# A change to a kernel

A Trainium2 kernel in raw Bass. Each change is traced through the code before it is run; then its result is given, and at the end why.

## The inputs

From the reference program:

~~~python
kernel_name = 'mk_adj_ffn_d2_adj_r2_b4b8c9'
~~~

The reference program's inputs, by name, type and shape:

~~~text
x: float32 [4096, 256]
adj: float32 [4096, 4096]
L0_gnn_W: float32 [256, 256]
L0_gnn_b: float32 [256]
L0_ffn_Wg: float32 [256, 8]
L0_ffn_bg: float32 [8]
L0_ffn_W1: float32 [8, 256, 1024]
L0_ffn_b1: float32 [8, 1024]
L0_ffn_W2: float32 [8, 1024, 256]
L0_ffn_b2: float32 [8, 256]
L1_gnn_W: float32 [256, 256]
L1_gnn_b: float32 [256]
~~~

## The kernel

This version passes the check below. Parts that the changes do not touch are left out, as marked.

~~~python
import concourse.bass as bass
from concourse import mybir
P = 128
T = 4096
NT = T // P
D = 256
DC = D // P
F = 1024
FC = F // P
E = 8
G = 8
NG = NT // G
SWEEP = 1024
NS = T // SWEEP
OT = SWEEP // P
# ... lines 16 to 22 stand in the diff
SR = SLOT // P
MAX_SLOTS = (2 * T + E * (SLOT - 1)) // SLOT
MAX_PAIRS = (MAX_SLOTS + 1) // 2
BLOCKS = 2 * MAX_PAIRS * SR
WS = 64.0
YS = 256.0
EPS = 1e-5
F32 = mybir.dt.float32
F16 = mybir.dt.float16
# ... lines 32 to 35 left out
AX = mybir.AxisListType.X
ds = bass.ds
UNITS = 2 * E * DC
W2_UNIT0 = E * DC
# ... lines 40 to 46 left out
FLAG = 1.875
SUM_SCALE = 0.25
SUM2_SCALE = 1.0 / 512
W0C = D + 2 + E
class Steps:
    def __init__(self, eng, sem, base=0):
        self.eng, self.sem, self.base, self.n = eng, sem, base, 0
    def did(self, ins):
        ins.then_inc(self.sem, 1)
        self.n += 1
    def wait(self):
        self.eng.wait_ge(self.sem, self.base + self.n)
    def link(self, ins):
        self.did(ins)
        self.wait()
def program(nc, x, adjT, W0, b0, Wg, bg, W1, b1t, W2, b2, WL, bL, identity, upper, out):
    ln_rows = nc.dram_tensor("ln_rows", [T + P, ROW], F32, kind="Internal").ap()
    x_rows = nc.dram_tensor("x_rows", [T + P, D], F32, kind="Internal").ap()
    end = nc.sbuf_usable_end - 32
    bottom = -(-nc.sbuf_base // 64) * 64
    X_AT = (end - NT * D * 4) // 64 * 64
    W_AT = X_AT + NT * D * 4 - UNITS * 2 * 1024 * 2
    size = {F32: 4, F16: 2, I32: 4, I16: 2}
    class Region:
        def __init__(self, at, top):
            self.at, self.top = at, top
        def __call__(self, name, shape, dt):
            n = size[dt]
            for k in shape[1:]:
                n *= k
            t = nc.alloc_sbuf_tensor_at(name, shape, dt, offset=self.at)
            self.at += -(-n // 64) * 64
            assert self.at <= self.top, (name, self.at, self.top)
            return t
    keep = Region(bottom, W_AT)
    ident = keep("ident", [P, P], F32)
    ident16 = keep("ident16", [P, P], F16)
    before = keep("before", [P, P], F32)
# ... lines 85 to 87 left out
    zeros16 = keep("zeros16", [P, P], F16)
    bL_all = keep("bL_all", [P, D], F32)
    bg_all = keep("bg_all", [P, E], F32)
    w0s = keep("w0s", [P, 2, DC, W0C], F16)
    wLs = keep("wLs", [P, 2, DC, D], F16)
# ... lines 93 to 95 left out
    val_i = keep("val_i", [P, NT], I32)
    val = keep("val", [P, NT], F32)
# ... lines 98 to 105 left out
    stats = keep("stats", [P, G, 6], F32)
    mv = keep("mv", [P, G, 2], F32)
    carry = keep("carry", [P, 2], F32)
    ve = keep("ve", [P, G], F32)
    std = keep("std", [P, G], F32)
    rstd = keep("rstd", [P, G], F32)
    nt1 = keep("nt1", [P, G], F32)
    nt2 = keep("nt2", [P, G], F32)
    degp = keep("degp", [P, NS, NT], F32)
    rdeg = keep("rdeg", [P, NT], F32)
    dinv = keep("dinv", [P, NT], F32)
# ... lines 117 to 121 left out
    WORK_AT = keep.at
    x_sb = Region(X_AT, end)("x_sb", [P, NT, D], F32)
    experts = Region(W_AT, end)("experts", [P, UNITS, 2, 1024], F16)
    work = Region(WORK_AT, W_AT)
    agg = work("agg", [P, NT, D], F32)
    AFTER_AGG = work.at
    HALF_UNIT = 512
    w1_flat = experts[:, 0:W2_UNIT0, :, :].rearrange("p u h (k f) -> p (u h k) f", f=HALF_UNIT)
    def w1_part(half, h):
        return w1_flat[:, ds(half * 2 + h, 1), :].rearrange("p a f -> p (a f)")
# ... lines 132 to 137 stand in the diff
    def sem(name):
        if name not in sems:
            sems[name] = nc.alloc_semaphore(name)
        return sems[name]
    def tile_stats(v, st, b, row):
# ... lines 143 to 175 stand in the diff
            for left, right in ((hi, 0), (lo, 0), (hi, 1)):
                last = pe.matmul(dst, left[:, c, cols], w[:, right, c, 0:width], start=(k == 0), stop=(k == 3 * DC - 1))
                k += 1
        return last
    def flags_of(tile):
        return tile.bitcast(F16).rearrange("p (i two) -> p i two", two=2)[:, :, 1]
    w = Region(W_AT + W2_UNIT0 * 4096, X_AT)
    feat0 = w("feat0", [P, NT, 2, D], F16)
    w = Region(X_AT, end)
    adj_f = [w(f"adj_f{b}", [P, SWEEP], F32) for b in range(RING)]
    adj_0 = [flags_of(adj_f[b][:, :]) for b in range(RING)]
# ... lines 187 to 228 left out
    row = w("row", [P, 2, NT], F32)
# ... lines 230 to 256 left out
    adj_v = adjT.rearrange("(j p) i -> j p i", p=P)
    W1_unit = W1.rearrange("e (c p) f -> (e c) p f", p=P)
    mine = lambda s: pb[4 * (s % 2):4 * (s % 2) + 4]
    other = lambda s: pb[4 * ((s + 1) % 2):4 * ((s + 1) % 2) + 4]
# ... lines 261 to 264 left out
    for s, at in ((0, range(5, 30, 8)), (1, range(4, 30, 5)), (2, range(4, 30, 5))):
# ... lines 266 to 282 left out
    XT_FROM, ROWS_OUT_AT, ROWS_OUT_LAST = 14, 4, 20
    PIECES = ((0, 2), (2, 6), (8, 8), (16, 8), (24, 8))
    with nc.Block() as block:
        @block.sync
        def _(sp):
            def load_unit(u):
                sp.wait_ge(sem("unit_lo"), u + 1)
                sp.dma_start(unit_f[u % 2][:, :], W1_unit[u]).then_inc(sem(f"unit_loaded{u % 2}"), 16)
            for s in range(NS):
                for j in range(NT):
                    sp.wait_ge(sem("adj_used"), s * NT + j + 1)
                    sp.wait_ge(sem("deg_ready"), s * NT + j + 1)
                    sp.dma_start(adj_f[j % RING][:, :], adj_v[j, :, s * SWEEP:(s + 1) * SWEEP]).then_inc(sem(f"adj_full{j % RING}"), 16)
# ... lines 296 to 462 left out
            def low_sums(s):
                for k in range(4):
                    ib, c = k // DC, k % DC
                    v.wait_ge(sem("sum_hi_ready"), s * 4 + k + 1)
                    v.scalar_tensor_tensor(out=sum_lo[:, c, ib * HALF_SWEEP:(ib + 1) * HALF_SWEEP], in0=mine(s)[k][:, :],
                                           scalar=SUM_SCALE, in1=sum_hi[:, c, ib * HALF_SWEEP:(ib + 1) * HALF_SWEEP],
                                           op0=ALU.mult, op1=ALU.subtract).then_inc(sem("sum_lo_ready"), 1)
# ... lines 470 to 839 left out
        def _(pe):
            pe.sem_inc(sem("adj_used"), RING)
            def tile_sums(s, j):
                pe.wait_ge(sem(f"adj_full{j % RING}"), (s * (NT // RING) + j // RING) * 16 + 16)
                if s == 0:
                    pe.wait_ge(sem("hid_lo_ready"), j + 1 + 2)
                for h in range(2):
                    for c in range(DC):
                        for ib in range(IB):
                            last = pe.matmul(mine(s)[ib * DC + c][:, :], feat0[:, j, h, c * P:(c + 1) * P],
                                             adj_0[j % RING][:, ib * HALF_SWEEP:(ib + 1) * HALF_SWEEP],
                                             start=(j == 0 and h == 0), stop=(j == NT - 1 and h == 1))
                last.then_inc(sem("adj_used"), 1)
            def rows_out(n, bank):
                k = n % OT
                project(pe, bank[:, 0:W0C], sum_hi, sum_lo, slice(k * P, (k + 1) * P), w0s, W0C).then_inc(sem("agg_ps_ready"), 1)
            def transpose_row(n):
# ... lines 857 to 863 left out
                last.then_inc(sem("xT_ps_ready"), 1)
            def gate_row(n):
# ... lines 866 to 873 left out
                last.then_inc(sem("xT_used"), 1)
            def weight_work(j):
                if j == 10:
# ... lines 877 to 879 left out
                    last.then_inc(sem("wg_sum_ready"), 1)
                if j == 16:
                    pe.wait_ge(sem("b0_loaded"), 16)
                    pe.wait_ge(sem("wgc_ready"), 1)
                    for kc in range(DC):
                        for c in range(DC):
                            last = pe.transpose(pb[7][:, kc * D + c * P:kc * D + (c + 1) * P], w_f[:, 0, c, kc * P:(kc + 1) * P], ident[:, :])
                    last.then_inc(sem("w0T_ps_ready"), 1)
                if j == 28:
                    pe.wait_ge(sem("w0T_ready"), 1)
                    for c in range(DC):
                        for kc in range(DC):
                            last = pe.matmul(pb[7][:, c * E:(c + 1) * E], w0T[:, kc, c * P:(c + 1) * P], wgc[:, kc, :],
                                             start=(kc == 0), stop=(kc == DC - 1))
                    last.then_inc(sem("w0g_ps_ready"), 1)
# ... lines 895 to 909 left out
            for s in range(1, NS):
# ... lines 911 to 913 left out
                else:
                    pe.wait_ge(sem("agg_taken"), (s - 1) * OT + 4)
                at = ROWS_OUT_LAST if s == NS - 1 else ROWS_OUT_AT
# ... lines 917 to 929 left out
            pe.wait_ge(sem("x1_ready"), (NS - 1) * OT)
            for k in range(OT):
                pe.wait_ge(sem("sum_lo_ready"), (NS - 1) * 4 + k // 4 * DC + DC)
# ... lines 933 to 935 left out
            pe.wait_ge(sem("tail_taken"), OT)
# ... lines 937 to 941 left out
            pe.matmul(pb[1][:, 0:NT * E], ones16[:, :], chosen[1], start=False, stop=True).then_inc(sem("ranks_ready"), 1)
# ... lines 943 to 952 left out
    act_h = [w(f"act_h{i}", [P, 2, FC, SLOT], F16) for i in range(2)]
# ... lines 954 to 958 left out
    y_f = w("y_f", [P, SR, D], F32)
    b2_all = w("b2_all", [P, E, D], F32)
    UH = 1024 // D
    with nc.Block() as block:
        @block.sync
# ... lines 964 to 969 stand in the diff
            more = pool.value_load(table[0:1, MORE_PAIRS:MORE_PAIRS + 1], min_val=T // SLOT - 1, max_val=MAX_PAIRS - 1)
            def gather(i, indices, at):
                for r in range(SR):
                    pool.indirect_dma_start(rows[i][:, r, :], None, ln_rows[:, :],
                                            bass.IndirectOffsetOnAxis(ap=indices[:, at + r:at + r + 1], axis=0)
                                            ).then_inc(sem(f"rows_loaded{i}"), 16)
            def add_rows(i, r):
                pool.indirect_dma_start(x_rows[:, :], bass.IndirectOffsetOnAxis(ap=token[i][:, r:r + 1], axis=0),
                                        y[i][:, r, :], None, compute_op=ALU.add).then_inc(sem("landed"), 16)
            def landed_until(s, r):
                pool.wait_ge(sem("landed"), (s * SR + r) * 16 + 16)
                pool.sem_inc(sem("waited"), 1)
            def take_tokens(s, i):
                pool.tensor_copy(token[i][:, :], tokens[:, ds(s * SR, (AHEAD + 1) * SR)]).then_inc(sem("token_ready"), 1)
                pool.wait_ge(sem("token_ready"), s + 1 + 1)
            def scaled(s):
                pool.wait_ge(sem("y_scaled"), (s + 2) * SR)
                pool.sem_inc(sem("waited"), 1)
# ... lines 988 to 998 left out
            with pool.Fori(0, more) as pr:
                for k in range(2):
# ... lines 1001 to 1005 left out
                    pool.sem_inc(sem("waited"), 1)
# ... lines 1007 to 1012 left out
                    pool.sem_inc(sem("y_free"), 1)
# ... lines 1014 to 1024 left out
            pool.sem_inc(sem("slots_done"), 1)
        @block.tensor
        def _(pe):
            pe.sem_inc(sem("rT_ps_ready"), 1)
            pe.sem_inc(sem("y_ps_ready"), 2)
            more = pe.value_load(table[0:1, MORE_PAIRS:MORE_PAIRS + 1], min_val=T // SLOT - 1, max_val=MAX_PAIRS - 1)
            def transposes(i):
                dst = pb[i][:, :].bitcast(F16).rearrange("p (h c n) -> p h c n", h=2, c=DC)
                for h in range(2):
                    for c in range(DC):
                        for r in range(SR):
                            last = pe.transpose(dst[:, h, c, r * P:(r + 1) * P],
                                                rows[i][:, r, 0:D].bitcast(F16)[:, h * D + c * P:h * D + (c + 1) * P], ident16[:, :])
                last.then_inc(sem("rT_ps_ready"), 1)
            def expert_of(s):
                return pe.value_load(table[0:1, ds(s, 1)], min_val=0, max_val=E - 1)
            def first_layer(s, i):
                e = expert_of(s)
                pe.wait_ge(sem("rT_ready"), s + 1 + 1)
                for q in range(FQ):
# ... lines 1045 to 1054 left out
                    last.then_inc(sem("act_ps_ready"), 1)
# ... lines 1056 to 1059 left out
            def second_layer(s, i):
                e = expert_of(s)
                pe.wait_ge(sem("y_taken"), s + 1 + 1)
                pe.wait_ge(sem("w2_parts"), e * 2 + 2)
# ... lines 1064 to 1073 left out
                last.then_inc(sem("y_ps_ready"), 1)
# ... lines 1075 to 1089 left out
        def _(a):
            a.sem_inc(sem("act_f_ready"), FQ)
            a.activation(warm[:, :], std[:, :], ACT.Gelu)
            more = a.value_load(table[0:1, MORE_PAIRS:MORE_PAIRS + 1], min_val=T // SLOT - 1, max_val=MAX_PAIRS - 1)
            with a.Fori(0, more + 1) as pr:
                for i in range(2):
                    s = pr * 2 + i
                    e = a.value_load(table[0:1, ds(s, 1)], min_val=0, max_val=E - 1)
                    for q in range(FQ):
                        a.wait_ge(sem("act_ps_ready"), s * FQ + q + 1)
                        a.wait_ge(sem("act_h_ready"), s * FQ + q + 1)
                        for k in range(2):
                            last = a.activation(act_f[q][:, k, :], pb[2 + q][:, k * SLOT:(k + 1) * SLOT], ACT.Gelu,
                                                bias=b1_sb[:, ds(e * FC + (2 * q + k), 1)], scale=1.0 / WS)
                        last.then_inc(sem("act_f_ready"), 1)
        @block.vector
        def _(v):
            v.sem_inc(sem("rT_ready"), 1)
            v.sem_inc(sem("act_h_ready"), FQ)
            v.sem_inc(sem("y_taken"), 2)
            v.sem_inc(sem("y_scaled"), SR)
# ... lines 1111 to 1129 left out
            def split_late(k):
                v.wait_ge(sem("late_hi"), k + 1)
                v.scalar_tensor_tensor(out=experts[:, LATE_UNIT0 + k, 1, :], in0=late_stage[k][:, :], scalar=WS,
                                       in1=experts[:, LATE_UNIT0 + k, 0, :], op0=ALU.mult, op1=ALU.subtract
                                       ).then_inc(sem("w2_parts"), 1)
            def take_y(s, i):
# ... lines 1136 to 1139 left out
                for r in range(SR):
                    last = v.scalar_tensor_tensor(out=y_f[:, r, :], in0=pb[6 + r][:, 0:D], scalar=1.0 / WS,
                                                  in1=b2_all[:, ds(e, 1), :].rearrange("p a d -> p (a d)"),
                                                  op0=ALU.mult, op1=ALU.add)
                last.then_inc(sem("y_taken"), 1)
# ... lines 1145 to 1149 left out
            v.sem_inc(sem("w2_parts"), LATE_UNIT0 - W2_UNIT0)
# ... lines 1151 to 1156 left out
            with v.Fori(0, more) as pr:
                for k in range(2):
                    s = pr * 2 + (k + 1)
                    split_hidden(s, (k + 1) % 2)
                    next_rows(s + 1, k)
                    take_y(s - 1, k)
# ... lines 1163 to 1184 stand in the diff
    hot = w("hot", [P, G, 3 * 16], F32)
    top = w("top", [P, G, 3], F32)
    idx = w("idx", [P, G, 3], F32)
    idx_i = w("idx_i", [P, G, 3], I32)
    val = w("val", [P, G], F32)
    val_i = w("val_i", [P, G], I32)
    sh_i = w("sh_i", [P, 2, G], I32)
    sh_f = w("sh_f", [P, 2, G], F32)
    flag = w("flag", [P, G, 3], F32)
    act2 = w("act2", [P, 2, G], F32)
    res = w("res", [P, G], F32)
    res_i = w("res_i", [P, G], I32)
    nib_i = w("nib_i", [P, G, 2], I32)
# ... lines 1198 to 1252 stand in the diff
                v.tensor_scalar(root_in[:, :], cnt[:, :], 1e-30, None, ALU.max).then_inc(sem("cnt_ready"), 1)
                v.wait_ge(sem("cnt_root"), 1)
                st.link(v.reciprocal(dinv[:, :], root[:, :]))
                st.link(v.tensor_tensor(square[:, :], dinv[:, :], dinv[:, :], ALU.mult))
                st.link(v.tensor_tensor(root[:, :], square[:, :], root_in[:, :], ALU.mult))
                st.link(v.tensor_scalar(square[:, :], root[:, :], -0.5, 1.5, ALU.mult, ALU.add))
                st.link(v.tensor_tensor(root[:, :], square[:, :], dinv[:, :], ALU.mult))
                st.link(v.scalar_tensor_tensor(out=dinv[:, :], in0=cnt[:, :], scalar=0.0, in1=root[:, :],
# ... lines 1261 to 1454 stand in the diff
    from concourse.bass_utils import run_bass_kernel_spmd
    arrays = {
        "x": np.asarray(x),
        "adjT": np.asarray(adj).T,
        "W0": np.asarray(L0_gnn_W), "b0": np.asarray(L0_gnn_b),
        "Wg": np.asarray(L0_ffn_Wg), "bg": np.asarray(L0_ffn_bg),
# ... lines 1461 to 1463 left out
        "WL": np.asarray(L1_gnn_W).T, "bL": np.asarray(L1_gnn_b),
# ... lines 1465 to 1474 left out
~~~

## The check

Each version is built for the chip and then run in the instruction-level simulator with its race detector on. The run must end, and the outputs must be finite and agree with the reference within bounds. A version can fail by a data race, a semaphore race, a deadlock, NaN or inf, wrong values, a read of memory that it has not written, or a refusal by the build. The simulator fills memory that was never written with NaN and refuses most reads of bytes that still belong to an earlier tile. The race detector takes semaphore waits and drains, with what follows from them, as order. Queue order serves between TensorE's matmuls and transposes, except in the row-tile case below; on another engine it does not order a compute instruction's write after an earlier compute instruction's read, whatever the distance. It also counts as data races, when nothing orders them, two engines on one PSUM bank and 32-partition quadrant, reads included; two matmuls from different row tiles of one tiling mode into one bank and quadrant; and two Pool instructions in which different Q7 cores both read or both write the same 16 partitions, the cores being counted from each operand's start partition. A wait on an engine's compute instruction covers its earlier compute instructions. Most reads of SBUF or PSUM bytes last written under another tensor's name are refused, padding included.

## Change 1, to the kernel above

~~~diff
--- before.py
+++ after.py
@@ -16,7 +16,7 @@
 RING = 8
 NJG = NT // RING
 RING2 = 16
-NJG2 = NT // RING2
+EARLY = 4
 HALF_SWEEP = 512
 IB = SWEEP // HALF_SWEEP
 SLOT = 256
@@ -132,6 +132,7 @@
     stage = [Region(X_AT + 16384 + k * 4096, end)(f"stage{k}", [P, 1024], F32) for k in range(MIDDLE_RING)]
     late_stage = [Region(W_AT - 16384 + k * 4096, W_AT)(f"late_stage{k}", [P, 1024], F32) for k in range(UNITS - LATE_UNIT0)]
     LATE_AT = W_AT - 16384
+    adj_early = [Region(LATE_AT + k * 4096, W_AT)(f"adj_early{k}", [P, SWEEP], F32) for k in range(EARLY)]
     W2_u = W2.rearrange("e (h f p) d -> (e h) p f d", p=P, f=FC // 2)
     pb = [nc.alloc_psum_tensor(f"bank{i}", [P, 512], F32) for i in range(8)]
     sems = {}
@@ -143,33 +144,9 @@
         st.wait()
         st.did(v.memset(carry[:, 0:1], 0.0))
         st.did(v.bn_stats(stats[:, b, :], row))
-    def norm_stats(v, st, tile, tag, turn):
-        if tile is not None:
-            st.did(v.memset(carry[:, 0:1], 0.0))
-            for b in range(G):
-                st.did(v.bn_stats(stats[:, b, :], tile(b)))
-        st.wait()
-        st.did(v.memset(carry[:, 1:2], 0.0))
-        for b in range(G):
-            st.did(v.bn_aggr(mv[:, b, :], stats[:, b, :]))
-        st.wait()
-        v.tensor_scalar(ve[:, :], mv[:, :, 1], EPS, None, ALU.add).then_inc(sem(tag + "var_ready"), 1)
-        v.wait_ge(sem(tag + "std_ready"), turn + 1)
-        st.link(v.reciprocal(rstd[:, :], std[:, :]))
-        st.link(v.tensor_tensor(nt1[:, :], rstd[:, :], rstd[:, :], ALU.mult))
-        st.link(v.tensor_tensor(nt2[:, :], nt1[:, :], ve[:, :], ALU.mult))
-        st.link(v.tensor_scalar(nt1[:, :], nt2[:, :], -0.5, 1.5, ALU.mult, ALU.add))
-        st.link(v.tensor_tensor(nt2[:, :], nt1[:, :], rstd[:, :], ALU.mult))
-        st.link(v.tensor_copy(rstd[:, :], nt2[:, :]))
-    NORM_STEPS = 2 * G + 8
-    NORM_STEPS_TILEWISE = NORM_STEPS - 1 + G
     def norm_root(a, tag, turn):
         a.wait_ge(sem(tag + "var_ready"), turn + 1)
         a.activation(std[:, :], ve[:, :], ACT.Sqrt).then_inc(sem(tag + "std_ready"), 1)
-    def transpose_tile(pe, src, dst):
-        for c in range(DC):
-            last = pe.transpose(dst[:, c * P:(c + 1) * P], src[:, c * P:(c + 1) * P], ident[:, :])
-        return last
     def project(pe, dst, hi, lo, cols, w, width):
         k = 0
         for c in range(DC):
@@ -964,6 +941,9 @@
         def _(sp):
             sp.dma_start(b2_all[:, :, :].rearrange("p e n -> p (e n)"), b2.rearrange("(a e) n -> a (e n)", a=1).partition_broadcast(P)
                          ).then_inc(sem("b2_loaded"), 16)
+            sp.wait_ge(sem("w2_parts"), UNITS - W2_UNIT0)
+            for j in range(EARLY):
+                sp.dma_start(adj_early[j][:, :], adj_v[j, :, 0:SWEEP]).then_inc(sem(f"adj_g_full{j}"), 16)
         @block.gpsimd
         def _(pool):
             pool.sem_inc(sem("y_free"), 2)
@@ -1163,22 +1143,27 @@
             split_hidden(more * 2 + 1, 1)
             take_y(more * 2, 0)
             take_y(more * 2 + 1, 1)
-    w = Region(WORK_AT, X_AT)
+    w = Region(WORK_AT, LATE_AT)
     feat = w("feat", [P, NT, 2, D], F16)
-    adj_g = [w(f"adj_g{b}", [P, SWEEP], F32) for b in range(RING2)]
-    adj_1 = [flags_of(adj_g[b][:, :]) for b in range(RING2)]
     agg_hi = w("agg_hi", [P, DC, SWEEP], F16)
     agg_lo = w("agg_lo", [P, DC, SWEEP], F16)
+    w = Region(W_AT, X_AT)
+    adj_g = adj_early + [w(f"adj_g{b}", [P, SWEEP], F32) for b in range(EARLY, RING2)]
+    adj_1 = [flags_of(adj_g[b][:, :]) for b in range(RING2)]
     scale = w("scale", [P, G], F32)
     scaled = w("scaled", [P, 2, D], F32)
-    eye = w("eye", [P, P], F16)
+    grow = w("grow", [P, P], F32)
     dinv_y = w("dinv_y", [P, NT], F32)
     cnt = w("cnt", [P, NT], F32)
     root_in = w("root_in", [P, NT], F32)
     root = w("root", [P, NT], F32)
     square = w("square", [P, NT], F32)
     proj = w("proj", [P, 2, D], F32)
-    z = w("z", [P, G, D], F32)
+    made = [w(f"made{i}", [P, G, D], F32) for i in range(2)]
+    factor = w("factor", [P, G], F32)
+    shift = w("shift", [P, G], F32)
+    LOOKED = 112
+    z = w("z", [P, G, LOOKED], F32)
     rank = w("rank", [P, 3 * 16], F32)
     step16_i = w("step16_i", [P, 16], I32)
     step16 = w("step16", [P, 16], F32)
@@ -1198,55 +1183,84 @@
     nib = w("nib", [P, G, 2], F32)
     add32 = w("add32", [P, G, 2, 16], F32)
     out_v = out.rearrange("(n p) d -> p n d", p=P)
+    x2_v = x_rows[0:T, :].rearrange("(n p) d -> p n d", p=P)
     MARK, OP_SHL, OP_SHR, ALU_LO, OUTPUT_LO = 0, 39, 40, 64, 128
-    assert OT == G and NJG2 == 2 and OT == 4 * NJG2
-    OUT_AT = (4, 7, 10, 13)
+    assert ALU_LO + 48 == LOOKED
+    GROUPS = ((0, 8), (8, 8), (16, 8), (24, 4), (28, 4))
+    LAST_GROUP = len(GROUPS) - 1
+    assert sum(tiles for _, tiles in GROUPS) == NT
+    ROWS_FROM = 3
+    last_banks = [pb[k] for k in (2, 3, 6, 7)]
+    def halves(s):
+        return GROUPS[s][1] * P // HALF_SWEEP
+    def sums_before(s):
+        return sum(halves(i) * DC for i in range(s))
+    def slot_of(s, j):
+        return (s * NT + j) % RING2
+    def loads_of(s, j):
+        return ((s * NT + j) // RING2 + 1) * 16
+    def own(s, j):
+        return GROUPS[s][0] <= j < GROUPS[s][0] + GROUPS[s][1]
+    def bank_of(s, k):
+        return last_banks[k] if s == LAST_GROUP else other(s + 1)[k % 4]
     with nc.Block() as block:
         @block.sync
         def _(sp):
-            for g in range(NG):
-                sp.dma_start(x_sb[:, g * G:(g + 1) * G, :], x_rows[g * G * P:(g + 1) * G * P, :].rearrange("(n p) d -> p n d", p=P)
-                             ).then_inc(sem(f"x2_loaded{g}"), 16)
-            for s in range(NS):
-                with sp.Fori(0, NJG2) as jg:
-                    for b in range(RING2):
-                        sp.wait_ge(sem("adj_g_used"), jg * RING2 + (s * NT + b + 1))
-                        sp.dma_start(adj_g[b][:, :], adj_v[ds(jg * RING2 + b, 1), :, s * SWEEP:(s + 1) * SWEEP]
-                                     .rearrange("a p i -> p (a i)")).then_inc(sem(f"adj_g_full{b}"), 16)
-            sp.wait_ge(sem("out_ready"), NG)
-            sp.wait_ge(sem("rest_added"), 2 * NG)
-            sp.dma_start(out_v[:, (NG - 1) * G:, :], x_sb[:, (NG - 1) * G:, :]).then_inc(sem("last_stored"), 16)
+            def load_x2(g):
+                at, tiles = PIECES[g]
+                sp.dma_start(x_sb[:, at:at + tiles, :], x2_v[:, at:at + tiles, :]).then_inc(sem(f"x_loaded{g}"), 16)
+            def load_tile(s, j):
+                at, tiles = GROUPS[s]
+                sp.wait_ge(sem("adj_g_used"), s * NT + j + 1)
+                sp.dma_start(adj_g[slot_of(s, j)][:, 0:tiles * P], adj_v[j, :, at * P:(at + tiles) * P]
+                             ).then_inc(sem(f"adj_g_full{slot_of(s, j)}"), 16)
+            load_x2(0)
+            for g in range(1, len(PIECES)):
+                load_x2(g)
+                if g < 4:
+                    for j in range(g * 4, g * 4 + 4):
+                        load_tile(0, j)
+            for s in range(len(GROUPS)):
+                for j in range(16 if s == 0 else 0, NT):
+                    load_tile(s, j)
+            at, tiles = GROUPS[LAST_GROUP]
+            sp.wait_ge(sem("out_ready"), LAST_GROUP + 1)
+            sp.dma_start(out_v[:, at:at + tiles, :], made[LAST_GROUP % 2][:, 0:tiles, :]).then_inc(sem("last_stored"), 16)
             sp.wait_ge(sem("last_stored"), 16)
         @block.gpsimd
         def _(pool):
             pool.iota(step16_i[:, :], [[1, 16]], base=0, channel_multiplier=0).then_inc(sem("step16_ready"), 1)
-            def add_rest(g):
-                pool.wait_ge(sem("z_ready"), g + 1)
-                for cols in (slice(0, OUTPUT_LO), slice(OUTPUT_LO + 32, D)):
-                    rest = x_sb[:, g * G:(g + 1) * G, cols]
-                    pool.tensor_tensor(rest, rest, z[:, :, cols], ALU.add).then_inc(sem("rest_added"), 1)
-            def store(g):
-                pool.wait_ge(sem("out_ready"), g + 1)
-                pool.wait_ge(sem("rest_added"), 2 * g + 2)
-                pool.dma_start(out_v[:, g * G:(g + 1) * G, :], x_sb[:, g * G:(g + 1) * G, :]).then_inc(sem("out_stored"), 16)
+            def add_self(s, t):
+                k = t - GROUPS[s][0]
+                square_block = adj_g[slot_of(s, t)][:, k * P:(k + 1) * P]
+                pool.wait_ge(sem(f"adj_g_full{slot_of(s, t)}"), loads_of(s, t))
+                pool.tensor_tensor(square_block, square_block, grow[:, :], ALU.mult).then_inc(sem("self_scaled"), 1)
+                pool.wait_ge(sem("self_scaled"), t + 1)
+                pool.tensor_tensor(square_block, square_block, ident[:, :], ALU.add).then_inc(sem("self_added"), 1)
+            def store(s):
+                at, tiles = GROUPS[s]
+                pool.wait_ge(sem("out_ready"), s + 1)
+                pool.dma_start(out_v[:, at:at + tiles, :], made[s % 2][:, 0:tiles, :]).then_inc(sem(f"out_stored{s % 2}"), 16)
             pool.sem_inc(sem("feat_ready"), 2)
-            with pool.Fori(0, NT // 2) as h:
-                for i in range(2):
-                    n = h * 2 + i
-                    pool.wait_ge(sem("feat_hi_ready"), n + 1)
-                    pool.sem_inc(sem("waited"), 1)
-                    pool.tensor_tensor(feat[:, ds(n, 1), 1, :].rearrange("p a d -> p (a d)"), scaled[:, i, :],
-                                       feat[:, ds(n, 1), 0, :].rearrange("p a d -> p (a d)"), ALU.subtract
-                                       ).then_inc(sem("feat_ready"), 1)
-            for g in range(NG - 1):
-                add_rest(g)
-                store(g)
-            add_rest(NG - 1)
-            pool.wait_ge(sem("out_stored"), 16 * (NG - 1))
+            pool.wait_ge(sem("grow_ready"), 1)
+            for n in range(NT):
+                if own(0, n):
+                    add_self(0, n)
+                pool.wait_ge(sem("feat_hi_ready"), n + 1)
+                pool.tensor_tensor(feat[:, n, 1, :], scaled[:, n % 2, :], feat[:, n, 0, :], ALU.subtract
+                                   ).then_inc(sem("feat_ready"), 1)
+            for s in range(1, len(GROUPS)):
+                at, tiles = GROUPS[s]
+                for t in range(at, at + tiles):
+                    add_self(s, t)
+                store(s - 1)
+            for k in range(2):
+                pool.wait_ge(sem(f"out_stored{k}"), (LAST_GROUP + 1 - k) // 2 * 16)
         @block.vector
         def _(v):
             v.sem_inc(sem("proj_ready"), 4)
             v.sem_inc(sem("x3_ready"), 2)
+            v.tensor_scalar(grow[:, :], ident[:, :], 254.0, 1.0, ALU.mult, ALU.add).then_inc(sem("grow_ready"), 1)
             def count_roots():
                 st = Steps(v, sem("v_root"))
                 st.link(v.tensor_scalar(cnt[:, :], tail[:, :, 0], 1.0 / (FLAG * SUM_SCALE), 1.0, ALU.mult, ALU.add))
@@ -1261,194 +1275,181 @@
                                                op0=ALU.is_gt, op1=ALU.mult))
             count_roots()
             st = Steps(v, sem("v_const2"))
-            v.tensor_scalar(eye[:, :], ident[:, :], FLAG, None, ALU.mult).then_inc(sem("eye_ready"), 1)
             st.did(v.tensor_scalar(dinv_y[:, :], dinv[:, :], 1.0 / (YS * FLAG * SUM2_SCALE * WS), None, ALU.mult))
             v.wait_ge(sem("step16_ready"), 1)
             st.link(v.tensor_copy(step16[:, :], step16_i[:, :]))
             for k in range(3):
                 st.did(v.tensor_scalar(rank[:, k * 16:(k + 1) * 16], step16[:, :], -1.0, 16.0, ALU.mult, ALU.add))
             st.wait()
+            def factors(st, tiles, tag, turn):
+                part = slice(0, tiles)
+                st.wait()
+                st.did(v.memset(carry[:, 1:2], 0.0))
+                for b in range(tiles):
+                    st.did(v.bn_aggr(mv[:, b, :], stats[:, b, :]))
+                st.wait()
+                v.tensor_scalar(ve[:, part], mv[:, part, 1], EPS, None, ALU.add).then_inc(sem(tag + "var_ready"), 1)
+                v.wait_ge(sem(tag + "std_ready"), turn + 1)
+                st.link(v.reciprocal(rstd[:, part], std[:, part]))
+                st.link(v.tensor_tensor(nt1[:, part], rstd[:, part], rstd[:, part], ALU.mult))
+                st.link(v.tensor_tensor(nt2[:, part], nt1[:, part], ve[:, part], ALU.mult))
+                st.link(v.tensor_scalar(nt1[:, part], nt2[:, part], -0.5, 1.5, ALU.mult, ALU.add))
+                st.link(v.tensor_tensor(rstd[:, part], nt1[:, part], rstd[:, part], ALU.mult))
             def low_sums(s):
-                for k in range(4):
+                for k in range(halves(s) * DC):
                     ib, c = k // DC, k % DC
-                    v.wait_ge(sem("agg_hi_ready"), s * 4 + k + 1)
+                    v.wait_ge(sem("agg_hi_ready"), sums_before(s) + k + 1)
                     v.scalar_tensor_tensor(out=agg_lo[:, c, ib * HALF_SWEEP:(ib + 1) * HALF_SWEEP], in0=mine(s)[k][:, :],
                                            scalar=SUM2_SCALE, in1=agg_hi[:, c, ib * HALF_SWEEP:(ib + 1) * HALF_SWEEP],
                                            op0=ALU.mult, op1=ALU.subtract).then_inc(sem("agg_lo_ready"), 1)
-            def add_bias(n, i, bank):
+            def add_bias(n, bank):
                 v.wait_ge(sem("proj_ps_ready"), n + 1)
                 v.wait_ge(sem("x3_ready"), n + 1)
-                v.scalar_tensor_tensor(out=proj[:, i, :], in0=bank, scalar=dinv_y[:, ds(n, 1)], in1=bL_all[:, :],
+                v.scalar_tensor_tensor(out=proj[:, n % 2, :], in0=bank[:, 0:D], scalar=dinv_y[:, n:n + 1], in1=bL_all[:, :],
                                        op0=ALU.mult, op1=ALU.add).then_inc(sem("proj_ready"), 1)
-            def add_relu(n, i):
+            def add_relu(n):
                 v.wait_ge(sem("proj_ready"), n + 1 + 4)
-                row = x_sb[:, ds(n, 1), :].rearrange("p a d -> p (a d)")
-                v.scalar_tensor_tensor(out=row, in0=proj[:, i, :], scalar=0.0, in1=row, op0=ALU.max, op1=ALU.add
-                                       ).then_inc(sem("x3_ready"), 1)
-            def finish_rows(g, st, tilewise=False):
-                n = g * G
-                v.wait_ge(sem("x3_ready"), n + G + 2)
-                norm_stats(v, st, None if tilewise else lambda b: x_sb[:, n + b, :], "n3_", g)
-                if g:
-                    v.wait_ge(sem("rest_added"), 2 * g)
-                for b in range(G):
-                    st.did(v.tensor_scalar(z[:, b, :], x_sb[:, n + b, :], mv[:, b, 0:1], rstd[:, b:b + 1],
+                v.scalar_tensor_tensor(out=x_sb[:, n, :], in0=proj[:, n % 2, :], scalar=0.0, in1=x_sb[:, n, :],
+                                       op0=ALU.max, op1=ALU.add).then_inc(sem("x3_ready"), 1)
+            def finish_rows(s, st):
+                n, tiles = GROUPS[s]
+                part = slice(0, tiles)
+                factors(st, tiles, "n3_", s)
+                if s:
+                    v.wait_ge(sem("out_made"), n)
+                st.link(v.tensor_scalar(factor[:, part], rstd[:, part], 1.0, None, ALU.add))
+                v.scalar_tensor_tensor(out=shift[:, part], in0=mv[:, part, 0], scalar=-1.0, in1=rstd[:, part],
+                                       op0=ALU.mult, op1=ALU.mult).then_inc(sem("factors_ready"), 1)
+                for b in range(tiles):
+                    st.did(v.tensor_scalar(z[:, b, :], x_sb[:, n + b, 0:LOOKED], mv[:, b, 0:1], rstd[:, b:b + 1],
                                            ALU.subtract, ALU.mult))
                 st.wait()
-                v.sem_inc(sem("z_ready"), 1)
-                yield
-                st.link(v.scalar_tensor_tensor(out=hot[:, :, :], in0=z[:, :, ALU_LO:ALU_LO + 48], scalar=0.5,
-                                               in1=rank[:, :].unsqueeze(1).broadcast_to([P, G, 48]),
+                hot_s, top_s, idx_s, idx_is = hot[:, part, :], top[:, part, :], idx[:, part, :], idx_i[:, part, :]
+                st.link(v.scalar_tensor_tensor(out=hot_s, in0=z[:, part, ALU_LO:ALU_LO + 48], scalar=0.5,
+                                               in1=rank[:, :].unsqueeze(1).broadcast_to([P, tiles, 48]),
                                                op0=ALU.is_gt, op1=ALU.mult))
-                st.link(v.tensor_reduce(top[:, :, :], hot[:, :, :].rearrange("p g (t k) -> p g t k", t=3), AX, ALU.max))
-                st.link(v.tensor_scalar(idx[:, :, :], top[:, :, :], -1.0, 16.0, ALU.mult, ALU.add))
-                st.link(v.scalar_tensor_tensor(out=idx_i[:, :, :], in0=top[:, :, :], scalar=0.0, in1=idx[:, :, :],
-                                               op0=ALU.is_gt, op1=ALU.mult))
-                st.link(v.tensor_copy(idx[:, :, :], idx_i[:, :, :]))
-                st.link(v.scalar_tensor_tensor(out=val_i[:, :], in0=idx[:, :, 1], scalar=16.0, in1=idx[:, :, 0],
+                st.link(v.tensor_reduce(top_s, hot_s.rearrange("p g (t k) -> p g t k", t=3), AX, ALU.max))
+                st.link(v.tensor_scalar(idx_s, top_s, -1.0, 16.0, ALU.mult, ALU.add))
+                st.link(v.scalar_tensor_tensor(out=idx_is, in0=top_s, scalar=0.0, in1=idx_s, op0=ALU.is_gt, op1=ALU.mult))
+                st.link(v.tensor_copy(idx_s, idx_is))
+                st.link(v.scalar_tensor_tensor(out=val_i[:, part], in0=idx[:, part, 1], scalar=16.0, in1=idx[:, part, 0],
                                                op0=ALU.mult, op1=ALU.add))
-                st.did(v.tensor_tensor(sh_i[:, 0, :], val_i[:, :], idx_i[:, :, 2], ALU.logical_shift_left))
-                st.did(v.tensor_tensor(sh_i[:, 1, :], val_i[:, :], idx_i[:, :, 2], ALU.logical_shift_right))
-                yield
-                st.did(v.tensor_scalar(flag[:, :, 0], z[:, :, MARK], 0.5, None, ALU.is_gt))
-                st.did(v.tensor_scalar(flag[:, :, 1:3], z[:, :, OP_SHL:OP_SHR + 1], 0.5, None, ALU.is_gt))
+                st.did(v.tensor_tensor(sh_i[:, 0, part], val_i[:, part], idx_i[:, part, 2], ALU.logical_shift_left))
+                st.did(v.tensor_tensor(sh_i[:, 1, part], val_i[:, part], idx_i[:, part, 2], ALU.logical_shift_right))
+                st.did(v.tensor_scalar(flag[:, part, 0], z[:, part, MARK], 0.5, None, ALU.is_gt))
+                st.did(v.tensor_scalar(flag[:, part, 1:3], z[:, part, OP_SHL:OP_SHR + 1], 0.5, None, ALU.is_gt))
                 st.wait()
-                st.link(v.tensor_single_scalar(sh_i[:, 0, :], sh_i[:, 0, :], 255, ALU.bitwise_and))
-                st.did(v.tensor_copy(sh_f[:, :, :], sh_i[:, :, :]))
-                st.did(v.tensor_tensor(act2[:, 0, :], flag[:, :, 0], flag[:, :, 1], ALU.mult))
-                st.link(v.tensor_tensor(act2[:, 1, :], flag[:, :, 0], flag[:, :, 2], ALU.mult))
-                st.link(v.tensor_tensor(val[:, :], act2[:, 0, :], act2[:, 1, :], ALU.is_lt))
-                st.link(v.tensor_tensor(res[:, :], act2[:, 0, :], sh_f[:, 0, :], ALU.mult))
-                st.link(v.tensor_tensor(sh_f[:, 0, :], val[:, :], sh_f[:, 1, :], ALU.mult))
-                st.link(v.tensor_tensor(res[:, :], res[:, :], sh_f[:, 0, :], ALU.add))
-                st.link(v.tensor_scalar(res_i[:, :], res[:, :], 0.0, 255.0, ALU.max, ALU.min))
-                st.did(v.tensor_single_scalar(nib_i[:, :, 0], res_i[:, :], 15, ALU.bitwise_and))
-                st.did(v.tensor_single_scalar(nib_i[:, :, 1], res_i[:, :], 4, ALU.arith_shift_right))
-                st.link(v.tensor_tensor(act2[:, 0, :], act2[:, 0, :], val[:, :], ALU.add))
-                st.did(v.tensor_scalar(act2[:, 1, :], act2[:, 0, :], 2.0, None, ALU.mult))
-                st.link(v.tensor_copy(nib[:, :, :], nib_i[:, :, :]))
-                yield
-                st.link(v.tensor_tensor(add32[:, :, :, :], step16[:, :].unsqueeze(1).unsqueeze(1).broadcast_to([P, G, 2, 16]),
-                                        nib[:, :, :].unsqueeze(3).broadcast_to([P, G, 2, 16]), ALU.is_equal))
-                flat = add32[:, :, :, :].rearrange("p g t k -> p g (t k)")
-                st.link(v.tensor_tensor(flat, flat, act2[:, 1, :].unsqueeze(2).broadcast_to([P, G, 32]), ALU.mult))
-                st.link(v.tensor_tensor(z[:, :, OUTPUT_LO:OUTPUT_LO + 32], z[:, :, OUTPUT_LO:OUTPUT_LO + 32], flat, ALU.add))
-                hit = slice(OUTPUT_LO, OUTPUT_LO + 32)
-                st.link(v.tensor_tensor(x_sb[:, n:n + G, hit], x_sb[:, n:n + G, hit], z[:, :, hit], ALU.add))
-                v.sem_inc(sem("out_ready"), 1)
-            for g in range(NG):
-                n = g * G
-                st = Steps(v, sem("v_norm2"), g * (NORM_STEPS + 1))
-                v.wait_ge(sem(f"x2_loaded{g}"), 16)
-                norm_stats(v, st, lambda b: x_sb[:, n + b, :], "n2_", g)
-                st.link(v.scalar_tensor_tensor(out=scale[:, :], in0=rstd[:, :], scalar=YS, in1=dinv[:, n:n + G],
+                st.link(v.tensor_single_scalar(sh_i[:, 0, part], sh_i[:, 0, part], 255, ALU.bitwise_and))
+                st.did(v.tensor_copy(sh_f[:, :, part], sh_i[:, :, part]))
+                st.did(v.tensor_tensor(act2[:, 0, part], flag[:, part, 0], flag[:, part, 1], ALU.mult))
+                st.link(v.tensor_tensor(act2[:, 1, part], flag[:, part, 0], flag[:, part, 2], ALU.mult))
+                st.link(v.tensor_tensor(val[:, part], act2[:, 0, part], act2[:, 1, part], ALU.is_lt))
+                st.link(v.tensor_tensor(res[:, part], act2[:, 0, part], sh_f[:, 0, part], ALU.mult))
+                st.link(v.tensor_tensor(sh_f[:, 0, part], val[:, part], sh_f[:, 1, part], ALU.mult))
+                st.link(v.tensor_tensor(res[:, part], res[:, part], sh_f[:, 0, part], ALU.add))
+                st.link(v.tensor_scalar(res_i[:, part], res[:, part], 0.0, 255.0, ALU.max, ALU.min))
+                st.did(v.tensor_single_scalar(nib_i[:, part, 0], res_i[:, part], 15, ALU.bitwise_and))
+                st.did(v.tensor_single_scalar(nib_i[:, part, 1], res_i[:, part], 4, ALU.arith_shift_right))
+                st.link(v.tensor_tensor(act2[:, 0, part], act2[:, 0, part], val[:, part], ALU.add))
+                st.did(v.tensor_scalar(act2[:, 1, part], act2[:, 0, part], 2.0, None, ALU.mult))
+                st.link(v.tensor_copy(nib[:, part, :], nib_i[:, part, :]))
+                st.link(v.tensor_tensor(add32[:, part, :, :], step16[:, :].unsqueeze(1).unsqueeze(1).broadcast_to([P, tiles, 2, 16]),
+                                        nib[:, part, :].unsqueeze(3).broadcast_to([P, tiles, 2, 16]), ALU.is_equal))
+                flat = add32[:, part, :, :].rearrange("p g t k -> p g (t k)")
+                st.link(v.tensor_tensor(flat, flat, act2[:, 1, part].unsqueeze(2).broadcast_to([P, tiles, 32]), ALU.mult))
+                hit = made[s % 2][:, part, OUTPUT_LO:OUTPUT_LO + 32]
+                v.wait_ge(sem("out_made"), n + tiles)
+                v.tensor_tensor(hit, hit, flat, ALU.add).then_inc(sem("out_ready"), 1)
+            st = Steps(v, sem("v_norm2"))
+            for g, (at, tiles) in enumerate(PIECES):
+                v.wait_ge(sem(f"x_loaded{g}"), 32)
+                st.wait()
+                st.did(v.memset(carry[:, 0:1], 0.0))
+                for b in range(tiles):
+                    st.did(v.bn_stats(stats[:, b, :], x_sb[:, at + b, :]))
+                factors(st, tiles, "n2_", g)
+                st.link(v.scalar_tensor_tensor(out=scale[:, 0:tiles], in0=rstd[:, 0:tiles], scalar=YS, in1=dinv[:, at:at + tiles],
                                                op0=ALU.mult, op1=ALU.mult))
-                assert st.n == NORM_STEPS + 1
-                for k in range(G):
-                    v.wait_ge(sem("feat_ready"), n + k + 1)
-                    v.tensor_scalar(scaled[:, k % 2, :], x_sb[:, n + k, :], mv[:, k, 0:1], scale[:, k:k + 1],
+                for k in range(tiles):
+                    v.wait_ge(sem("feat_ready"), at + k + 1)
+                    v.tensor_scalar(scaled[:, (at + k) % 2, :], x_sb[:, at + k, :], mv[:, k, 0:1], scale[:, k:k + 1],
                                     ALU.subtract, ALU.mult).then_inc(sem("scaled_ready"), 1)
-            st3 = Steps(v, sem("v_norm3"))
-            for s in range(1, NS):
-                low_sums(s - 1)
-                with v.Fori(0, NJG2) as jg:
-                    for m in range(5):
-                        if m < 4:
-                            add_bias(jg * 4 + ((s - 1) * OT + m), m % 2, other(s)[m][:, 0:D])
-                        if m:
-                            add_relu(jg * 4 + ((s - 1) * OT + m - 1), (m - 1) % 2)
-                for _ in finish_rows(s - 1, st3):
-                    pass
-            low_sums(NS - 1)
-            n = (NS - 1) * OT
-            st = st3
-            for k in range(OT + 2):
-                if k < OT:
-                    add_bias(n + k, k % 2, (other(NS - 1) + mine(NS - 1))[k][:, 0:D])
-                if 1 <= k <= OT:
-                    add_relu(n + k - 1, (k - 1) % 2)
-                if k >= 2:
-                    v.wait_ge(sem("x3_ready"), n + k - 2 + 1 + 2)
-                    tile_stats(v, st, k - 2, x_sb[:, n + k - 2, :])
-            for _ in finish_rows(NS - 1, st, tilewise=True):
-                pass
+            st = Steps(v, sem("v_norm3"))
+            for s, (n, tiles) in enumerate(GROUPS):
+                low_sums(s)
+                for k in range(tiles + 2):
+                    if k < tiles:
+                        add_bias(n + k, bank_of(s, k))
+                    if 1 <= k <= tiles:
+                        add_relu(n + k - 1)
+                    if k >= 2:
+                        v.wait_ge(sem("x3_ready"), n + k - 2 + 1 + 2)
+                        tile_stats(v, st, k - 2, x_sb[:, n + k - 2, :])
+                finish_rows(s, st)
         @block.scalar
         def _(a):
             def high_sums(s):
                 a.wait_ge(sem("adj_g_used"), (s + 1) * NT + RING2)
-                if s == 0:
-                    a.wait_ge(sem("eye_added"), 1)
-                else:
-                    a.wait_ge(sem("proj_ps_ready"), s * OT)
-                for k in range(4):
+                if s:
+                    a.wait_ge(sem("proj_ps_ready"), GROUPS[s][0])
+                for k in range(halves(s) * DC):
                     ib, c = k // DC, k % DC
                     a.activation(agg_hi[:, c, ib * HALF_SWEEP:(ib + 1) * HALF_SWEEP], mine(s)[k][:, :], ACT.Copy,
                                  scale=SUM2_SCALE).then_inc(sem("agg_hi_ready"), 1)
+            def make_rows(s):
+                n, tiles = GROUPS[s]
+                a.wait_ge(sem("factors_ready"), s + 1)
+                if s >= 2:
+                    a.wait_ge(sem(f"out_stored{s % 2}"), s // 2 * 16)
+                for b in range(tiles):
+                    a.activation(made[s % 2][:, b, :], x_sb[:, n + b, :], ACT.Identity, bias=shift[:, b:b + 1], scale=factor[:, b:b + 1]
+                                 ).then_inc(sem("out_made"), 1)
             a.wait_ge(sem("cnt_ready"), 1)
             a.activation(root[:, :], root_in[:, :], ACT.Sqrt).then_inc(sem("cnt_root"), 1)
-            for g in range(NG):
-                n = g * G
+            for g, (at, tiles) in enumerate(PIECES):
                 norm_root(a, "n2_", g)
-                for k in range(G):
-                    a.wait_ge(sem("scaled_ready"), n + k + 1)
-                    a.copy(feat[:, n + k, 0, :], scaled[:, k % 2, :]).then_inc(sem("feat_hi_ready"), 1)
-            for s in range(NS):
+                for n in range(at, at + tiles):
+                    a.wait_ge(sem("scaled_ready"), n + 1)
+                    a.copy(feat[:, n, 0, :], scaled[:, n % 2, :]).then_inc(sem("feat_hi_ready"), 1)
+            for s in range(len(GROUPS)):
                 high_sums(s)
-                if s:
-                    norm_root(a, "n3_", s - 1)
-            norm_root(a, "n3_", NS - 1)
+                norm_root(a, "n3_", s)
+                make_rows(s)
         @block.tensor
         def _(pe):
             pe.sem_inc(sem("adj_g_used"), RING2)
-            pe.wait_ge(sem("eye_ready"), 1)
-            def open_sums(s):
-                for bank in mine(s):
-                    pe.matmul(bank[:, :], zeros16[:, :], zeros16[:, 0:1].broadcast_to([P, HALF_SWEEP]), start=True, stop=False,
-                              skip_group_check=True)
-            def add_self(s):
-                for k in range(OT):
-                    for h in range(2):
-                        for c in range(DC):
-                            last = pe.matmul(mine(s)[k * P // HALF_SWEEP * DC + c][:, k * P % HALF_SWEEP:k * P % HALF_SWEEP + P],
-                                             feat[:, s * OT + k, h, c * P:(c + 1) * P], eye[:, :],
-                                             start=False, stop=False, skip_group_check=True)
-                last.then_inc(sem("eye_added"), 1)
-            def tile_sums(s, jg, b):
-                pe.wait_ge(sem(f"adj_g_full{b}"), jg * 16 + (s * (16 * NJG2) + 16))
+            def tile_sums(s, j):
+                b = slot_of(s, j)
+                pe.wait_ge(sem(f"adj_g_full{b}"), loads_of(s, j))
                 if s == 0:
-                    pe.wait_ge(sem("feat_ready"), jg * RING2 + (b + 1 + 2))
+                    pe.wait_ge(sem("feat_ready"), j + 1 + 2)
+                if own(s, j):
+                    pe.wait_ge(sem("self_added"), j + 1)
                 for h in range(2):
                     for c in range(DC):
-                        for ib in range(IB):
-                            last = pe.matmul(mine(s)[ib * DC + c][:, :],
-                                             feat[:, ds(jg * RING2 + b, 1), h, c * P:(c + 1) * P].rearrange("p a d -> p (a d)"),
+                        for ib in range(halves(s)):
+                            last = pe.matmul(mine(s)[ib * DC + c][:, :], feat[:, j, h, c * P:(c + 1) * P],
                                              adj_1[b][:, ib * HALF_SWEEP:(ib + 1) * HALF_SWEEP],
-                                             start=False, stop=False, skip_group_check=True)
+                                             start=(j == 0 and h == 0), stop=(j == NT - 1 and h == 1))
                 last.then_inc(sem("adj_g_used"), 1)
-            def rows_out(cols, dst):
-                project(pe, dst, agg_hi, agg_lo, cols, wLs, D).then_inc(sem("proj_ps_ready"), 1)
-            for s in range(NS):
+            def rows_out(s, k):
+                project(pe, bank_of(s, k)[:, 0:D], agg_hi, agg_lo, slice(k * P, (k + 1) * P), wLs, D).then_inc(sem("proj_ps_ready"), 1)
+            for s in range(len(GROUPS)):
                 if s >= 2:
-                    pe.wait_ge(sem("proj_ready"), (s - 1) * OT + 4)
-                open_sums(s)
-                if s:
-                    add_self(s)
-                with pe.Fori(0, NJG2) as jg:
-                    for b in range(RING2):
-                        tile_sums(s, jg, b)
-                        if s and b in OUT_AT:
-                            m = OUT_AT.index(b)
-                            if m == 0:
-                                pe.wait_ge(sem("agg_lo_ready"), s * 4)
-                            pe.wait_ge(sem("proj_ready"), jg * 4 + ((s - 1) * OT + m + 1))
-                            rows_out(ds(jg * 4 * P + m * P, P), other(s)[m][:, 0:D])
-                if s == 0:
-                    add_self(s)
-            for k in range(OT):
-                pe.wait_ge(sem("agg_lo_ready"), (NS - 1) * 4 + k // 4 * DC + DC)
-                if k == 0:
-                    pe.wait_ge(sem("proj_ready"), (NS - 1) * OT + 4)
-                rows_out(slice(k * P, (k + 1) * P), (other(NS - 1) + mine(NS - 1))[k][:, 0:D])
+                    pe.wait_ge(sem("proj_ready"), GROUPS[s - 1][0] + 4)
+                for j in range(NT):
+                    tile_sums(s, j)
+                    k = j - ROWS_FROM
+                    if s and 0 <= k < GROUPS[s - 1][1]:
+                        if k == 0:
+                            pe.wait_ge(sem("agg_lo_ready"), sums_before(s))
+                        if k >= 4:
+                            pe.wait_ge(sem("proj_ready"), GROUPS[s - 1][0] + k + 1)
+                        rows_out(s - 1, k)
+            pe.wait_ge(sem("agg_lo_ready"), sums_before(len(GROUPS)))
+            pe.wait_ge(sem("proj_ready"), GROUPS[LAST_GROUP][0] + 4)
+            for k in range(GROUPS[LAST_GROUP][1]):
+                rows_out(LAST_GROUP, k)
 def kernel(x, adj, L0_gnn_W, L0_gnn_b, L0_ffn_Wg, L0_ffn_bg, L0_ffn_W1, L0_ffn_b1, L0_ffn_W2, L0_ffn_b2, L1_gnn_W, L1_gnn_b):
     import numpy as np
     import concourse.bacc as bacc
~~~

### Trace

1. Hunks, in order.
- `NJG2` goes; `EARLY = 4`.
- `adj_early`: four [P, 1024] F32 tensors at `LATE_AT`, on the bytes of `late_stage`.
- `norm_stats`, `NORM_STEPS*` and `transpose_tile` go.
- Block 2 sync: waits `w2_parts`, then loads adjacency tiles 0..3 and increments `adj_g_full0..3`.
- Block 3 layout: `feat`, `agg_hi`, `agg_lo` below `LATE_AT`; `adj_g[4..15]`, `grow`, `made`, `factor`, `shift`, small `z` between `W_AT` and `X_AT`.
- `GROUPS` of 8, 8, 8, 4, 4 tiles, with new bank functions.
- Sync: x in `PIECES` on `x_loaded{g}`, waited at 32; unrolled tile loads.
- Pool: `add_self` edits the adjacency in place; stores from `made`.
- Vector: `factors`, new `finish_rows`. Scalar: `make_rows`. PE: no `eye` matmuls, new start/stop flags and waits.

2. Early loads. Does the DMA overwrite a `late_stage` still being read? `W2_UNIT0` = 16, `UNITS` = 32, so the wait is for 16. `late_stage` has `UNITS - LATE_UNIT0` tensors; at 4096 bytes in 16384 that is 4. Vector adds `LATE_UNIT0 - W2_UNIT0` = 12 by `sem_inc` and one per `split_late`. Only 12 + 4 gives 16, and `split_late` first waits `late_hi`, so the high-half reader is covered as well. The top of block 2's work region is in a line left out; the existing name `LATE_AT` stands just below `late_stage`. Nothing printed conflicts.

3. Slot counts. Early loads give slots 0..3 the value 16. In block 3, g = 1, 2, 3 load tiles 4..15. Tile 16 goes to slot 0 and waits `adj_g_used` >= 17, which is 16 initial plus tile 0 finished; `loads_of(0,16)` = 32. Middle: (1,8) is index 40, slot 8, `loads_of` 48, the third load of slot 8. Last: (4,31) is index 159, slot 15, 160, the tenth load. Each reload follows PE's use, and PE waited for the full count, so two loads never share a count in flight. The Trainium skill's DMA page warns of exactly that sharing; it does not arise.

4. Arithmetic of `add_self`. F32 1.0 is 0x3F800000; its upper half as F16 is 1.875. `grow` is 255 on the diagonal and 1 elsewhere. A diagonal 0 becomes 1.0, flag 1.875. A diagonal 1 becomes 256.0 = 0x43800000, upper half 0x4380 = 3.75 = 2 × 1.875. Off-diagonal values are unchanged. That equals the old FLAG·(A+I). Column block `k = t - GROUPS[s][0]` is the diagonal within the group's loaded columns.

5. Ordering of `add_self`. Pool waits the load, multiplies, waits `self_scaled` >= t+1, adds, raises `self_added`. All operands are SBUF with start partition 0. The tiles run 0..31 in order (0..7 in the feature loop, 8..15, and so on), so PE's `self_added` >= j+1 names tile j. The next DMA to the slot waits for PE, hence for Pool. `grow` is awaited through `grow_ready`.

6. Feature phase. `scaled[:, n % 2, :]` is written after `feat_ready` >= n+1; with 2 initial this means n-1 subtractions done, so the buffer's former user n-2 is done. Pieces start at 0, 2, 8, 16, 24 and the parity is global. `mv` is rewritten by `bn_aggr` after an `st.wait` covering `bn_stats` issued after the last scaled read. `x_loaded{g}` >= 32 assumes 16 from block 1; those loads are in lines left out.

7. PSUM, groups 0..2. `halves` is 2, 2, 2, 1, 1, and `sums_before` is 0, 4, 8, 12, 14, 16. Group 0 sums in pb0..3 and group 1 in pb4..7. During s=1, row 0 of group 0 goes to `other(1)[0]` = pb0 after `agg_lo_ready` >= 4, so Scalar and Vector have read all four sums. Row 4 reuses pb0 after `proj_ready` >= 5 = 4 initial + row 0 read. s=2 restarts pb0..3 after `proj_ready` >= 12, rows 0..7 read. s=3 waits 20, rows 0..15 read, freeing pb4..7.

8. PSUM, last groups. s=4 waits 28: rows 0..23 read, so pb0, pb1 are free for its sums and pb2, pb3 for later. During it group 3's rows use pb4..7; pb4 and pb5 held sums already read by `agg_lo_ready` >= 14. Final rows go to pb2, 3, 6, 7 after `proj_ready` >= 32, rows 0..27 read. In the half copies Vector reads bank k only after Scalar's `agg_hi_ready` for k, while Scalar reads k+1. No shared bank.

9. Accumulation. `start=(j == 0 and h == 0)` occurs once for each (ib, c), and each pair has its own bank, so the flag clears no other group's bits. This matches the PSUM page of the Trainium skill. For four tiles only 512 columns are loaded and `halves` = 1 reads exactly those, so no unwritten columns enter.

10. `agg_hi` reuse. `high_sums(s)` waits `adj_g_used` >= (s+1)·32+16, all tiles summed, and `proj_ps_ready` >= `GROUPS[s][0]`, all former rows projected. `agg_lo` follows through `agg_hi_ready`.

11. Group finish. `add_bias` waits `x3_ready` >= n+1, so row n-2 has left `proj[:, n % 2, :]`. Stats of row r wait `x3_ready` >= r+3, which is row r's own increment over the initial 2. `factor` and `shift` are overwritten only after `out_made` >= n, all earlier rows made. `mv` read by the `shift` instruction, outside `st`, is followed by `z` instructions and `st.wait`, which cover it. The next `ve` write follows `std_ready` from its former reader.

12. Output values. The old result was x + (x-mean)·rstd + additions. The new one is x·(1+rstd) + (-mean·rstd), then the additions in columns 128..159: the same function. `z` keeps columns 0..111; the reads are 0, 39, 40 and 64..111. Scalar's `Identity` with [P,1] bias and scale pointers is legal. Vector adds `flat` after `out_made` >= n+tiles.

13. Can the engines cycle? Pool blocks at `store(0)` after `add_self(1,15)`. It needs rows 0..7, projected by PE at s=1, j=3..10; PE's s=1 own tiles 8..15 are already served. PE at s=2, tile 16 needs Pool past `store(0)`, which needs only Scalar's `make_rows(0)` and Vector. `low_sums(1)` follows `finish_rows(0)`, and needs `high_sums(1)`, which follows `make_rows(0)`. `make_rows(2)` needs store 0 and `make_rows(3)` needs store 1, issued after `add_self(2,23)`. `make_rows(4)` needs `out_stored0` >= 32, stores 0 and 2. Pool's final waits are 32 and 32 for stores 0, 2 and 1, 3; sync stores group 4. No cycle.

14. Space. Above `W_AT`: 12·4096 = 49152, `made` 16384, `z` 3584, `scaled` and `proj` 4096, the rest a few KiB, against `X_AT - W_AT` = 131072 - 32768 = 98304. Below `LATE_AT`, 40960 bytes are needed; the total of `keep` cannot be formed. `adj_early` and `adj_g` are read under the names they are loaded with.

15. Weighing. No fault was found. What remains lies in left-out lines: block 1's `x_loaded` counts, block 2's region top, other uses of removed helpers. The riskiest new access is Pool's in-place edit of a streamed tile, closed by `pe.wait_ge(sem("self_added"), j + 1)`; the early load is closed by the `w2_parts` wait. The forecast is that the version passes.

Verdict before the run: it passes the check (chance of passing: 82 in 100).

### Result

The version passed the check. It also gave the right result on a Trainium2 chip.

## Why change 1 passed

A near version failed with a semaphore race:

~~~text
SemaphoreRace: Activation (I-9182) waits for semaphore $233 out_stored >= 16, which can be met by Pool (I-8019) (incremented it to 16) and also by Pool (I-8053) (incremented it to 32): on hardware the wait may pass after either.
~~~

From that version to this one:

~~~diff
--- before.py
+++ after.py
@@ -1241,5 +1241,5 @@
                 at, tiles = GROUPS[s]
                 pool.wait_ge(sem("out_ready"), s + 1)
-                pool.dma_start(out_v[:, at:at + tiles, :], made[s % 2][:, 0:tiles, :]).then_inc(sem("out_stored"), 16)
+                pool.dma_start(out_v[:, at:at + tiles, :], made[s % 2][:, 0:tiles, :]).then_inc(sem(f"out_stored{s % 2}"), 16)
             pool.sem_inc(sem("feat_ready"), 2)
             pool.wait_ge(sem("grow_ready"), 1)
@@ -1255,5 +1255,6 @@
                     add_self(s, t)
                 store(s - 1)
-            pool.wait_ge(sem("out_stored"), 16 * LAST_GROUP)
+            for k in range(2):
+                pool.wait_ge(sem(f"out_stored{k}"), (LAST_GROUP + 1 - k) // 2 * 16)
         @block.vector
         def _(v):
@@ -1400,5 +1401,5 @@
                 a.wait_ge(sem("factors_ready"), s + 1)
                 if s >= 2:
-                    a.wait_ge(sem("out_stored"), 16 * (s - 1))
+                    a.wait_ge(sem(f"out_stored{s % 2}"), s // 2 * 16)
                 for b in range(tiles):
                     a.activation(made[s % 2][:, b, :], x_sb[:, n + b, :], ACT.Identity, bias=shift[:, b:b + 1], scale=factor[:, b:b + 1]
~~~

The easiest place to break was the completion signal of the output stores, which share the two `made` buffers. Scalar must know that `store(s - 2)` has left `made[s % 2]` before it refills that buffer.

In the near version all of Pool's stores raised one `out_stored`. `store(1)` waits only for `out_ready` >= 2, not for `store(0)` to land, so both can be in flight. The message names Scalar's wait for 16 as met by a Pool increment to 16 and by one to 32. Those are likely `store(0)` and `store(1)`, and the wait likely the one in `make_rows(2)`.

Here `.then_inc(sem(f"out_stored{s % 2}"), 16)` separates them. On `out_stored0`, the increment to 32 comes from `store(2)`. That store needs `out_ready` >= 3, hence `make_rows(2)`, which has already passed `a.wait_ge(sem(f"out_stored{s % 2}"), s // 2 * 16)` at 16. `make_rows(4)` waits for 32, after which Pool adds nothing to it. `out_stored1` works the same way through `make_rows(3)`. Pool's last waits are (5 - 0) // 2 * 16 = 32 and (5 - 1) // 2 * 16 = 32.

The rule behind the message, for DMA increments of 16 on one semaphore: an increment that a wait does not count must be ordered after the wait or after the increments that it counts. The Trainium skill's DMA page gives the chip reason: DMAs in flight on one semaphore can fill each other's count.

The trace in hindsight. The forecast was right. Step 13 lists the right store counts, `out_stored0` >= 32 for stores 0 and 2 and the final 32 and 32, but only to rule out a cycle. It never asks whether two stores in flight can raise one semaphore. Step 3 applied that very test to the adjacency loads, not to the stores, so the place that failed in the near version was closed only in part. Step 2 rested on left-out lines for the region top and the value of `LATE_UNIT0`; step 6 for the first 16 on `x_loaded{g}`; step 14 for the size of `keep`. The simulator pass settles these for the checker, and the reported chip run gave the right result.

To carry over. When a change double-buffers output through DMA stores, check, for each wait on a completion semaphore, that every increment which the wait does not count is ordered behind the wait or behind the increments that it counts.
